# A change to a kernel

A Trainium2 kernel in raw Bass. Each change is traced through the code before it is run; then its result is given, and at the end why.

## The inputs

From the reference program:

~~~python
kernel_name = 'mk_flamingo_gated_d1_seqx_r8_79acd5'
~~~

The reference program's inputs, by name, type and shape:

~~~text
x: float32 [2, 512, 128]
ctx_1024: float32 [2, 154, 128]
g_xattn: float32 [1]
g_ffn: float32 [1]
L0_xattn_Wq: float32 [128, 128]
L0_xattn_Wk: float32 [128, 128]
L0_xattn_Wv: float32 [128, 128]
L0_xattn_Wo: float32 [128, 128]
L0_ffn_Wr: float32 [128, 8]
L0_ffn_W1: float32 [8, 128, 512]
L0_ffn_b1: float32 [8, 512]
L0_ffn_W2: float32 [8, 512, 128]
L0_ffn_b2: float32 [8, 128]
~~~

## The kernel

This version passes the check below. Parts that the changes do not touch are left out, as marked.

~~~python
from contextlib import ExitStack
import concourse.bass as bass
from concourse import mybir
F32 = mybir.dt.float32
F32R = mybir.dt.float32r
BF16 = mybir.dt.bfloat16
F16 = mybir.dt.float16
U32 = mybir.dt.uint32
ALU = mybir.AluOpType
ACT = mybir.ActivationFunctionType
AX = mybir.AxisListType
P = 128
B, S, D = 2, 512, 128
C = 154
H, HD = 16, 8
T = B * S
NT = T // P
QT = S // P
C1 = C - P
CP = P + 32
Q1 = S - P
E, F = 8, 512
FC = F // P
TOPK = 2
# ... lines 25 to 30 stand in the diff
NEG = -1e30
EPS = 1e-5
FAR = 8192.0
NG = 4 * B
VW = 32
SPLIT_FIRST = 4
ON_CHIP = 2
# ... lines 38 to 42 left out
def build(nc, x, ctxT, gx, gf, wqT, wkT, wvT, woT, wr, w1, b1T, w2, b2T, out):
    with ExitStack() as stack:
        def sb(name, shape, dt=F32):
            return stack.enter_context(nc.sbuf_tensor(name, shape, dt))
        def psum(name, shape, dt=F32):
# ... lines 48 to 55 stand in the diff
        WR = sb("WR", [P, E])
        W1 = sb("W1", [P, 2, F])
        B1 = sb("B1", [P, E, FC])
        W2 = sb("W2", [P, 2, FC, D])
        B2 = sb("B2", [P, E])
        G = sb("G", [P, 2])
        zeros = sb("zeros", [P, D])
        slot0 = sb("slot0", [P, ROW])
        identf = sb("identf", [P, P])
        identb = sb("identb", [P, P], BF16)
        identr = sb("identr", [P, P], F32R)
        head_mask = sb("head_mask", [P, 4, 4])
        block_mask = sb("block_mask", [P, 4])
        minus_raw = sb("minus_raw", [P, 4, 2])
        minus_one = sb("minus_one", [P, 1])
        pack_q = sb("pack_q", [P, 2, 4, 4, 4, HD], F32R)
        mask_q = sb("mask_q", [P, 4, P], BF16)
        mask_k1 = sb("mask_k1", [P, 32], BF16)
        upto = sb("upto", [P, P], BF16)
# ... lines 75 to 81 stand in the diff
        rstd = sb("rstd", [P, NT])
        shift = sb("shift", [P, NT])
        xn_all = sb("xn_all", [P, 2 * NT * D])
        xn = xn_all[:, 0:NT * D].rearrange("p (n d) -> p n d", n=NT)
        xnT = xn_all[:, NT * D:2 * NT * D].rearrange("p (b q) -> p b q", b=B)
        q_all = sb("q_all", [P, 2 * B * S], F32R)
        qT = q_all[:, :].rearrange("p (w b q) -> p w b q", w=2, b=B)
        kT = sb("kT", [P, B, CP])
        kT_part = sb("kT_part", [P, 2, B, CP], F32R)
        shared = sb("shared", [P, B * H * C + B * 4 * P], F32R)
        kTr = shared[:, 0:B * H * C].rearrange("p (b h k) -> p b h k", b=B, h=H)
        q_pack_all = sb("q_pack_all", [P, 4 * B * S], F32R)
        q_pack = q_pack_all[:, :].rearrange("p (i b q) -> p i b q", i=4, b=B)
        pack_k = q_pack_all[:, 0:2 * 4 * P].rearrange("p (w i j s d) -> p w i j s d", w=2, i=4, j=4, s=4)
        w1_all = sb("w1_all", [P, E * 2 * F], F32R)
        k_pack = w1_all[:, SPLIT_FIRST * 2 * F:SPLIT_FIRST * 2 * F + 4 * B * CP].rearrange(
            "p (i b k) -> p i b k", i=4, b=B)
        k1 = shared[:, B * H * C:B * H * C + B * 4 * P].rearrange("p (b i j k) -> p b i j k", b=B, i=4, j=4)
        late = sb("late", [P, 2 * B * H * VW + 2 * S])
        v_all = late[:, 0:2 * B * H * VW]
        v0 = v_all[:, 0:B * H * VW].rearrange("p (b h d) -> p b h d", b=B, h=H)
        v1 = v_all[:, B * H * VW:2 * B * H * VW].rearrange("p (b i j d) -> p b i j d", b=B, i=4, j=4)
        top = sb("top", [P, QT, H, 4 * HD], F32R)
        p0_all = sb("p0_all", [P, 2 * 4 * S])
        p0 = p0_all[:, :].rearrange("p (t j q) -> p t j q", t=2, j=4)
        p1 = sb("p1", [P, 2, Q1])
        parts_all = sb("parts_all", [P, E * ST * ROW], F32R)
# ... lines 109 to 111 left out
        w_late = p0_all[:, :].rearrange("p (e w f) -> p e w f", e=E - SPLIT_FIRST, w=2)
        oT = late[:, 2 * B * H * VW:2 * B * H * VW + 2 * S].rearrange("p (t q) -> p t q", t=2)
        inv = sb("inv", [P, NG, QT, 4])
        attn = sb("attn", [P, QT, 4, 4, HD])
        attnT = CT[:, :, :].rearrange("p b k -> p (b k)")
        gate = sb("gate", [P, 2])
        x1 = X
        rows = sb("rows", [P, NT, ROW])
# ... lines 120 to 125 left out
        given = sb("given", [P, NT, E])
        logits = sb("logits", [P, NT, E])
        best = sb("best", [P, NT, E])
        best_at = sb("best_at", [P, NT, E], U32)
# ... lines 130 to 137 stand in the diff
        over = sb("over", [P, NT * TOPK])
        slot_of = sb("slot_of", [P, NT * TOPK], U32)
        xs = parts_all[:, :].bitcast(F32).rearrange("p (e n r) -> p e n r", e=E, n=ST)
        slot_f = sb("slot_f", [P, NT * TOPK])
        place_no = sb("place_no", [P, ON_CHIP, CAP])
        half_rows = ON_CHIP * QT * SLOTS
        sel_first = parts_all[:, 0:half_rows].rearrange("p (e t s) -> p e t s", e=ON_CHIP, t=QT)
        sel_last = shared[:, 0:2 * 2 * FC * SLOTS].rearrange("p (e x) -> p e x", e=ON_CHIP)[
            :, :, 0:QT * SLOTS].rearrange("p e (t s) -> p e t s", t=QT)
        rows_part = top[:, :, :, :].rearrange("p t h d -> p (t h d)").rearrange("p (w t d) -> p w t d", w=2, t=NT)
        def sel(e, t):
            return sel_first[:, e, t, :] if t < QT else sel_last[:, e, t - QT, :]
        xsT = q_all[:, 0:2 * 2 * SLOTS].rearrange("p (t w s) -> p t w s", t=2, w=2)
        hT = late[:, 0:2 * FC * SLOTS].rearrange("p (t c s) -> p t c s", t=2, c=FC)
        hT_part = shared[:, 0:2 * 2 * FC * SLOTS].rearrange("p (t w c s) -> p t w c s", t=2, w=2, c=FC)
        w1_part = w1_all[:, :].rearrange("p (e w f) -> p e w f", e=E, w=2)
        w2_low = sb("w2_low", [P, SPLIT_FIRST, 2, FC, D], F32R)
        w2_high = q_pack_all[:, 0:(E - SPLIT_FIRST) * 2 * FC * D].rearrange(
            "p (e w c d) -> p e w c d", e=E - SPLIT_FIRST, w=2, c=FC)
        def gathered(e):
            return ((sc1, av)[e] if e < ON_CHIP else turn[e % 2])[:, 0:SLOTS]
        def w1_whole(e):
            return W1[:, e % 2] if e < SPLIT_FIRST else w_late[:, e - SPLIT_FIRST, 0]
        def w2_whole(e):
            return W2[:, e % 2] if e < SPLIT_FIRST else w_late[:, e - SPLIT_FIRST, 1].rearrange(
                "p (c d) -> p c d", c=FC)
        def w2_part(e):
            return w2_low[:, e] if e < SPLIT_FIRST else w2_high[:, e - SPLIT_FIRST]
        y = p1[:, :, :].rearrange("p t (n d) -> p t n d", d=D)
# ... lines 167 to 174 stand in the diff
        turn = [psum(f"turn{n}", [P, 512]) for n in range(2)]
        x_in = [sem(f"x_in{b}") for b in range(B)]
        ctx_in, ctx_rep, wk_in, wv_in, wq_in, wo_in, small_in = (
            sem(n) for n in ("ctx_in", "ctx_rep", "wk_in", "wv_in", "wq_in", "wo_in", "small_in"))
# ... lines 179 to 181 left out
        consts1, consts2, consts3 = sem("consts1"), sem("consts2"), sem("consts3")
        laid = sem("laid")
        vec_step = sem("vec_step")
        var_ready, rstd_ready, xn_ready = sem("var_ready"), sem("rstd_ready"), sem("xn_ready")
# ... lines 186 to 203 left out
        diff_ready, ediff_ready = sem("diff_ready"), sem("ediff_ready")
        sent = sem("sent")
        shift_ready = sem("shift_ready")
        sel_ready, rows_high, rows_split = sem("sel_ready"), sem("rows_high"), sem("rows_split")
        xs_in = [sem(f"xs_in{e}") for e in range(E)]
        xsT_high = sem("xsT_high")
# ... lines 210 to 225 stand in the diff
        maxima_todo = [(b, qt, *h) for b in range(B) for i in range(4) for qt in range(QT)
                       for h in groups_of_heads(qt) if h[0] // 4 == i]
        shares = (7, 8, 6, 6, 6, 5, 5, 1)
# ... lines 229 to 235 left out
        for g in range(NG + 2):
# ... lines 237 to 240 left out
            turns += [("pack", g + 1)] if g + 1 < NG else []
# ... lines 242 to 248 left out
        def _(sp):
            sp.dma_start(X[:, 0:QT, :], x_d[:, 0:QT, :]).then_inc(x_in[0], 16)
            sp.dma_start(CT[:, :, 0:C], ctxT[:, :, 0:C]).then_inc(ctx_in, 16)
            sp.dma_start(CT[:, :, C:CP], ctxT[:, :, 0:CP - C]).then_inc(ctx_in, 16)
# ... lines 253 to 262 stand in the diff
            sp.dma_start(B1[:, :, :], b1T).then_inc(small_in, 16)
            sp.dma_start(WO[:, :], woT).then_inc(wo_in, 16)
            sp.dma_start(B2[:, :], b2T).then_inc(wo_in, 16)
            for e in range(E):
                if 2 <= e < SPLIT_FIRST:
                    sp.wait_ge(w_split, e - 1)
                if e == SPLIT_FIRST:
                    sp.wait_ge(pv_done, NG - 1)
                if e == SPLIT_FIRST + 2:
# ... lines 272 to 295 stand in the diff
            def step(ins):
                steps[0] += 1
                ins.then_inc(pool_step, 1)
# ... lines 299 to 305 stand in the diff
            step(pool.affine_select(out=identf[:, :], in_=identf[:, :], compare_op=ALU.not_equal, fill=1.0,
                                    base=0, pattern=[[-1, P]], channel_multiplier=1))
            step(pool.affine_select(out=head_mask[:, :, :], in_=head_mask[:, :, :], compare_op=ALU.is_ge,
                                    fill=0.0, base=0, pattern=[[-HD, 4], [-32, 4]], channel_multiplier=1))
            pool.affine_select(out=head_mask[:, :, :], in_=head_mask[:, :, :], compare_op=ALU.is_ge,
                               fill=0.0, base=HD - 1, pattern=[[HD, 4], [32, 4]],
                               channel_multiplier=-1).then_inc(consts1, 1)
            step(pool.memset(minus_raw[:, :, :], 0.0))
            step(pool.affine_select(out=minus_raw[:, :, :], in_=minus_raw[:, :, :], compare_op=ALU.not_equal,
                                    fill=-1.0, base=-3 * HD, pattern=[[-32, 4], [-1, 2]],
                                    channel_multiplier=1))
            def packing(dst, part_of):
                for pair, part in enumerate(part_of):
                    m = dst[:, part, :, :, pair, :]
                    last = pool.affine_select(out=m, in_=m, compare_op=ALU.not_equal, fill=1.0, base=0,
                                              pattern=[[-HD, 4], [-32, 4], [-1, HD]], channel_multiplier=1)
                return last
            def root(tiles, n):
                pool.wait_ge(var_ready, n)
                nc.gpsimd.tensor_tensor(rstd[:, slice(*tiles)], mean_var[:, slice(*tiles), 1],
                                        half[:, slice(*tiles)], ALU.pow).then_inc(rstd_ready, 1)
            step(pool.memset(mask_q[:, :, :], 0.0))
            pool.affine_select(out=mask_q[:, :, :], in_=mask_q[:, :, :], compare_op=ALU.is_ge, fill=NEG,
                               base=0, pattern=[[0, 4], [-1, P]], channel_multiplier=1)
            pool.tensor_copy(identr[:, :], identf[:, :])
            pool.tensor_copy(identb[:, :], identf[:, :]).then_inc(consts2, 1)
            root((0, QT), 1)
            root((QT, NT), 2)
# ... lines 334 to 337 left out
            for b in range(B):
                pool.tensor_copy(CT[:, b, CP:P + 4 * 32].rearrange("p (j k) -> p j k", k=32),
                                 CT[:, b, P:CP].unsqueeze(1).to_broadcast([P, 3, 32])).then_inc(ctx_rep, 1)
            def keys_for_max(b, h0):
                pool.tensor_tensor(kTr[:, b, h0:H],
                                   kT_part[:, 0, b, 0:C].unsqueeze(1).to_broadcast([P, H - h0, C]),
                                   head_mask[:, :, :].rearrange("p i j -> p (i j)")[:, h0:H].unsqueeze(2)
                                   .to_broadcast([P, H - h0, C]), ALU.mult).then_inc(kTr_ready, 1)
# ... lines 346 to 348 left out
            step(pool.memset(v0[:, :, :, HD:HD + 1], 1.0))
            for j in range(4):
                step(pool.memset(v1[32 * j:32 * j + C1, :, :, j, HD:HD + 1], 1.0))
            step(pool.memset(block_mask[:, :], 1.0))
            step(pool.affine_select(out=block_mask[:, :], in_=block_mask[:, :], compare_op=ALU.is_ge,
                                    fill=0.0, base=0, pattern=[[-32, 4]], channel_multiplier=1))
            step(pool.affine_select(out=block_mask[:, :], in_=block_mask[:, :], compare_op=ALU.is_ge,
                                    fill=0.0, base=31, pattern=[[32, 4]], channel_multiplier=-1))
            step(pool.memset(mask_k1[:, :], 0.0))
            for j in range(4):
                m = mask_k1[32 * j:32 * j + 32, :]
                step(pool.affine_select(out=m, in_=m, compare_op=ALU.is_ge, fill=NEG, base=0,
                                        pattern=[[1, 32]], channel_multiplier=-1))
            pool.memset(ones[:, :], 1.0).then_inc(consts3, 1)
            pool.wait_ge(k_packed, 4)
            for b in range(B):
                pool.tensor_tensor(k1[:, b], k_pack[:, :, b, P:CP].unsqueeze(2).to_broadcast([P, 4, 4, 32]),
                                   block_mask[:, :].unsqueeze(1).unsqueeze(3).to_broadcast([P, 4, 4, 32]),
                                   ALU.mult).then_inc(k_ready, 1)
# ... lines 368 to 370 left out
            pool.affine_select(out=upto[:, :], in_=upto[:, :], compare_op=ALU.is_ge, fill=0.0,
                               base=0, pattern=[[1, P]], channel_multiplier=-1)
            pool.iota(expert_no[:, :], pattern=[[1, E]], base=0, channel_multiplier=0,
                      allow_small_or_imprecise_dtypes=True)
            pool.iota(base[:, :, :], pattern=[[CAP, TOPK], [SLOTS, E]], base=-1, channel_multiplier=0,
                      allow_small_or_imprecise_dtypes=True)
# ... lines 377 to 386 stand in the diff
                pool.wait_ge(w_in[e], 32)
                w, part = ((w1_whole(e), w1_part[:, e]), (w2_whole(e), w2_part(e)))[n % 2]
                step(pool.tensor_copy(part[:, 0], w))
                last = pool.tensor_tensor(part[:, 1], w, part[:, 0], ALU.subtract)
                if n % 2:
                    last.then_inc(w_split, 1)
            def later_keys(g):
                pool.wait_ge(sc_free, 3 * g + 2)
                m = p0[:, g % 2, :, 0:P]
                pool.affine_select(out=m, in_=m, compare_op=ALU.is_ge, fill=0.0, base=0,
# ... lines 397 to 402 stand in the diff
                        out=slots, out_offset=bass.IndirectOffsetOnAxis(ap=slot_of[:, c:c + 1], axis=0),
                        in_=rows[:, t, :], in_offset=None,
                        bounds_check=E * SLOTS - 1, oob_is_err=False).then_inc(sent, 16)
# ... lines 406 to 432 stand in the diff
            act.dma_start(WQ[:, :], wqT).then_inc(wq_in, 16)
            def clear(dst, n):
                return act.activation(dst, zeros[:, :].unsqueeze(1).to_broadcast([P, n, D]), ACT.Copy)
            act.wait_ge(zero_ready, 1)
            clear(v_all[:, :], 2 * B * H * VW // D).then_inc(zeroed, 1)
            clear(top[:, :, :, :].rearrange("p t h d -> p (t h d)"), QT * H * 4 * HD // D).then_inc(zeroed, 1)
            act.wait_ge(kv_ps, 1)
            act.activation(kT[:, :, :], sc1[:, 0:B * CP], ACT.Copy).then_inc(kT_ready, 1)
            def turned_rows(b):
                act.wait_ge(xnT_ps, b + 1)
                act.activation(xnT[:, b, :], sc[:, b, :], ACT.Copy).then_inc(xnT_ready, 1)
            def high_queries(b):
                act.wait_ge(q_ps, b + 1)
                act.activation(qT[:, 0, b, :], (sc[:, 2, :], sc1[:, :])[b], ACT.Copy).then_inc(q_high, 1)
# ... lines 447 to 449 left out
            for i in range(4):
                act.wait_ge(k_packed_ps, i + 1)
                act.activation(k_pack[:, i], (sc1, av)[i % 2][:, 0:B * CP].rearrange("p (b k) -> p b k", b=B),
                               ACT.Identity, bias=minus_one[:, :]).then_inc(k_packed, 1)
            def place_values():
                act.wait_ge(kv_ps, 2)
                act.wait_ge(zeroed, 1)
                act.activation(v0[:, :, :, 0:HD],
                               av[:, 0:B * D].rearrange("p (b h d) -> p b h d", b=B, h=H),
                               ACT.Copy).then_inc(v_ready, 1)
                for j in range(4):
                    q = slice(32 * j, 32 * j + C1)
                    last_keys = av[q, B * D:2 * B * D].rearrange("p (b j i d) -> p b j i d", b=B, j=4, i=4)
                    act.activation(v1[q, :, :, j, 0:HD], last_keys[:, :, j], ACT.Copy).then_inc(v_ready, 1)
# ... lines 464 to 466 left out
            def pack(g):
                act.wait_ge(q_packed_ps, g + 1)
                act.activation(q_pack[:, g % 4, g // 4, :], turn[turns.index(("pack", g)) % 2][:, :],
                               ACT.Copy).then_inc(q_packed, 1)
# ... lines 471 to 473 left out
            act.activation(gate[:, :], G[:, :], ACT.Tanh).then_inc(gate_ready, 1)
            def high_weights(e):
                act.wait_ge(w_in[e], 32)
                act.activation(w1_part[:, e, 0], w1_whole(e), ACT.Copy)
                act.activation(w2_part(e)[:, 0], w2_whole(e), ACT.Copy).then_inc(w_high, 1)
            def copy_values(g):
                act.wait_ge(pv_done, g + 1)
# ... lines 481 to 486 stand in the diff
                    act.wait_ge(pv_done, g - 1)
                for pair in range(2):
                    heads = slice(2 * pair, 2 * pair + 2)
                    act.wait_ge(sc_full, 3 * g + pair + 1)
                    act.activation(p0[:, t, heads, :], sc[:, heads, :], ACT.Exp,
                                   scale=SCALE).then_inc(sc_free, 1)
                act.wait_ge(sc_full, 3 * g + 3)
                act.activation(p1[:, t, :], sc1[:, 0:Q1], ACT.Exp, scale=SCALE).then_inc(sc_free, 1)
                if g + 1 < NG:
# ... lines 496 to 501 stand in the diff
                    act.activation(rows[:, t, 0:D], x1[:, t, :], ACT.Identity, bias=shift[:, t:t + 1],
                                   scale=rstd[:, t:t + 1]).then_inc(rows_ready, 1)
            def high_of_rows(k):
# ... lines 505 to 522 stand in the diff
                    act.wait_ge(h_ps, FC * (e - 1))
                act.activation(xsT[:, e % 2, 0, :], gathered(e), ACT.Copy).then_inc(xsT_high, 1)
            def add_bias(e):
# ... lines 526 to 528 left out
                act.activation(yT[:, e % 2, 0:SLOTS], (sc1, av)[e % 2][:, 0:SLOTS], ACT.Identity,
# ... lines 530 to 532 left out
            def hidden(e):
                if e >= 2:
                    act.wait_ge(h_split, 2 * e - 2)
                for c in range(FC):
                    act.wait_ge(h_ps, FC * e + c + 1)
                    act.activation(hT[:, e % 2, c, :], sc[:, c, 0:SLOTS], ACT.Gelu,
                                   bias=B1[:, e, c:c + 1]).then_inc(h_ready, 1)
            for e in range(ON_CHIP):
                high_rows(e)
                hidden(e)
            for e in range(ON_CHIP):
                add_bias(e)
            high_rows(ON_CHIP)
            for e in range(ON_CHIP, E):
                if e + 1 < E:
                    high_rows(e + 1)
                hidden(e)
# ... lines 550 to 562 stand in the diff
            occupied = [None, None]
            def bank(reader=None):
                n = uses[0] % 2
# ... lines 566 to 568 left out
                if reader is None:
                    full[0] += 1
                    reader = (turn_free, full[0])
# ... lines 572 to 575 left out
            pe.matmul(sc1[:, 0:B * CP], WK[:, :], CT[:, :, 0:CP], start=True, stop=True).then_inc(kv_ps, 1)
            def queries(b):
# ... lines 578 to 580 left out
                pe.matmul((sc[:, 2, :], sc1[:, :])[b], WQ[:, :], xnT[:, b, :], start=True,
                          stop=True).then_inc(q_ps, 1)
            def turn_rows(b):
                pe.wait_ge(xn_ready, b + 1)
                for t in range(QT):
                    mm = pe.transpose(sc[:, b, t * P:t * P + P], xn[:, QT * b + t, :], identf[:, :])
# ... lines 587 to 593 left out
            def pack_keys(i):
                if i >= 2:
                    pe.wait_ge(k_packed, i - 1)
                for part in range(2):
                    mm = pe.matmul((sc1, av)[i % 2][:, 0:B * CP],
# ... lines 599 to 672 left out
            def post(k, n):
                tiles = range(*blocks[k])
                here = range(len(tiles))
                if n == 0:
                    pe.wait_ge(turn_free, use_of["fold", tiles[0] // QT * 4 + 3])
# ... lines 678 to 697 left out
                if n == 3:
                    pe.wait_ge(consts3, 2)
# ... lines 700 to 743 left out
            def project_values():
                pe.wait_ge(wv_in, 16)
                pe.wait_ge(ctx_rep, B)
# ... lines 747 to 773 left out
            pe.wait_ge(consts3, 1)
            for g in range(NG + 2):
# ... lines 776 to 794 left out
                if g + 1 < NG:
# ... lines 796 to 799 left out
                if 1 <= g <= NG:
                    values(g - 1)
                maxima(maxima_beside(g, 4))
                if 1 <= g <= NG:
# ... lines 804 to 812 left out
            def gather_on_chip(e, k):
# ... lines 814 to 816 left out
                if k == 0:
                    pe.wait_ge(sc_free, 3 * NG)
                    pe.wait_ge(oT_ready, NG)
                for t in range(*blocks[k]):
# ... lines 821 to 825 left out
            pe.wait_ge(sc_free, 3 * NG)
# ... lines 827 to 830 left out
            gather_on_chip(0, 0)
            gather_on_chip(1, 0)
            post(1, 3)
# ... lines 834 to 840 stand in the diff
                    pe.wait_ge(xsT_ready, e - 1)
                for n in range(ST):
                    m = P if n < ST - 1 else LAST
                    mm = pe.transpose(ps[:, n * P:n * P + m], xs[0:m, e, n, 0:D], identf[0:m, 0:m])
                mm.then_inc(xsT_ps, 1)
            def up(e):
                if e < SPLIT_FIRST:
                    pe.wait_ge(w_split, e + 1)
                else:
                    pe.wait_ge(w_late_split, e - SPLIT_FIRST + 1)
                pe.wait_ge(xsT_ready, e + 1)
                if e == 0:
                    pe.wait_ge(sc_free, 3 * NG)
                for c in range(FC):
                    if e:
                        pe.wait_ge(h_ready, FC * (e - 1) + c + 1)
                    for wp, xp in PRODUCTS:
                        mm = pe.matmul(sc[:, c, 0:SLOTS], w1_part[:, e, wp, c * P:c * P + P],
                                       xsT[:, e % 2, xp, :], start=(wp == xp == 0), stop=(wp == 1))
                    mm.then_inc(h_ps, 1)
            def down(e, chunks=range(FC)):
                ps = (sc1, av)[e % 2][:, 0:SLOTS]
                if e >= 2:
                    pe.wait_ge(y_ready, e - 1)
# ... lines 865 to 872 left out
            def turn_results(e):
                pe.wait_ge(yT_ready, e + 1)
                pe.wait_ge(padded, 1)
                for n in range(ST):
                    mm = pe.transpose((sc1, av)[e % 2][:, n * P:n * P + P], yT[:, e % 2, n * P:n * P + P],
# ... lines 878 to 901 left out
        def _(dve):
            steps, uses, banks, norms = [0], [0], [0], [0]
            def step(ins):
                steps[0] += 1
                ins.then_inc(vec_step, 1)
                dve.wait_ge(vec_step, steps[0])
# ... lines 908 to 914 left out
            def statistics(tiles, src):
                for t in range(*tiles):
                    last = dve.bn_stats(stats[:, t, :], src[:, t, :])
                step(last)
                for t in range(*tiles):
                    last = dve.bn_aggr(mean_var[:, t, :], stats[:, t, :])
                step(last)
                v = mean_var[:, slice(*tiles), 1]
                dve.tensor_scalar(v, v, EPS, None, ALU.add).then_inc(var_ready, 1)
            def layernorm(tiles, src, dst, ready):
                norms[0] += 1
                dve.wait_ge(rstd_ready, norms[0])
                for t in range(*tiles):
                    last = dve.tensor_scalar(dst[:, t, 0:D], src[:, t, :], mean_var[:, t, 0:1],
                                             rstd[:, t:t + 1], ALU.subtract, ALU.mult)
                last.then_inc(ready, 1)
            def maxima(todo):
                for b, qt, h0, nh, keys in todo:
                    ps = bank()
                    dve.tensor_reduce(top[:, qt, h0:h0 + nh, 3 * HD],
                                      ps[:, 0:nh * keys].rearrange("p (h k) -> p h k", h=nh),
                                      AX.X, ALU.max).then_inc(turn_free, 1)
            def normalise(g):
                ps = bank()[:, :].rearrange("p (t j d) -> p t j d", t=QT, j=4)
                step(dve.reciprocal(inv[:, g], ps[:, :, :, HD]))
                dve.tensor_tensor(attn[:, :, g % 4], ps[:, :, :, 0:HD],
                                  inv[:, g].unsqueeze(3).to_broadcast([P, QT, 4, HD]),
                                  ALU.mult).then_inc(turn_free, 1)
# ... lines 943 to 947 left out
            def router(part):
# ... lines 949 to 952 left out
                else:
                    tiles = slice(QT * part, QT * part + QT)
                    if part == 0:
                        dve.tensor_copy(WOR[:, :], ps[:, QT * E:QT * E + E])
                    dve.tensor_tensor(given[:, tiles, :], ps[:, 0:QT * E].rearrange("p (t e) -> p t e", e=E),
                                      std[:, tiles].unsqueeze(2).to_broadcast([P, QT, E]),
                                      ALU.mult).then_inc(turn_free, 1)
                    dve.wait_ge(turn_free, uses[0])
                dve.sem_inc(router_ready, 1)
            def add_attention(k):
                tiles = slice(*blocks[k])
                ps = bank()
                dve.scalar_tensor_tensor(x1[:, tiles, :].rearrange("p t d -> p (t d)"),
                                         ps[:, 0:(tiles.stop - tiles.start) * D], gate[:, 0:1],
                                         X[:, tiles, :].rearrange("p t d -> p (t d)"),
                                         ALU.mult, ALU.add).then_inc(turn_free, 1)
# ... lines 969 to 972 left out
            def row_logits(k):
# ... lines 974 to 976 left out
                dve.scalar_tensor_tensor(logits[:, t0:t1, :], ps[:, 0:(t1 - t0) * E].rearrange("p (t e) -> p t e", e=E),
                                         gate[:, 0:1], given[:, t0:t1, :], ALU.mult, ALU.add).then_inc(turn_free, 1)
                dve.wait_ge(turn_free, uses[0])
            def largest(k):
                for t in range(*blocks[k]):
                    last = dve.max(best[:, t, :], logits[:, t, :])
                return last
            def largest_at(k):
                for t in range(*blocks[k]):
                    last = dve.max_index(best_at[:, t, :], best[:, t, :], logits[:, t, :])
# ... lines 987 to 990 left out
            def mark(k):
                t0, t1 = blocks[k]
                n = t1 - t0
                dve.wait_ge(consts3, 2)
                dve.tensor_tensor(onehot[:, t0:t1].rearrange("p t k e -> p (t k) e"),
                                  expert_no[:, :].unsqueeze(1).to_broadcast([P, n * TOPK, E]),
                                  chosen[:, t0:t1, :].rearrange("p t k -> p (t k)").unsqueeze(2)
                                  .to_broadcast([P, n * TOPK, E]), ALU.is_equal).then_inc(onehot_ready, 1)
# ... lines 999 to 1016 left out
            def choose_and_add(k):
# ... lines 1018 to 1022 left out
                for t in range(*blocks[k]):
                    last = dve.bn_stats(stats[:, t, :], x1[:, t, :])
                step(last)
                chosen_experts(k)
                for t in range(*blocks[k]):
                    last = dve.bn_aggr(mean_var[:, t, :], stats[:, t, :])
# ... lines 1029 to 1031 left out
                dve.tensor_scalar(v, v, EPS, None, ALU.add).then_inc(var_ready, 1)
                places_of_experts(k)
            def select_rows(k, experts):
# ... lines 1035 to 1037 left out
                for t in range(t0, t1):
                    for c in range(TOPK):
                        last = dve.tensor_scalar(part[:, :, t - t0, c * CAP:c * CAP + CAP], place_no[:, experts],
                                                 float(c * CAP), slot_f[:, TOPK * t + c:TOPK * t + c + 1],
                                                 ALU.add, ALU.is_equal)
                last.then_inc(sel_ready, 1)
            def low_of_rows(k):
                tiles = slice(*blocks[k])
# ... lines 1046 to 1048 left out
            def scale_difference(k):
                tiles = slice(*blocks[k])
                dve.tensor_tensor(diff[:, tiles], diff[:, tiles], rstd[:, tiles], ALU.mult).then_inc(diff_ready, 1)
            def place(k):
# ... lines 1053 to 1055 left out
                dve.tensor_tensor(picked[:, cols, :],
                                  ps[:, 0:(t1 - t0) * TOPK * E].rearrange("p (c e) -> p c e", e=E),
                                  onehot[:, t0:t1].rearrange("p t k e -> p (t k) e"),
                                  ALU.mult).then_inc(turn_free, 1)
# ... lines 1060 to 1064 left out
                dve.tensor_tensor(slot_of[:, cols], first[:, cols], over[:, cols],
                                  ALU.add).then_inc(slot_ready, 1)
# ... lines 1067 to 1074 left out
            dve.tensor_reduce(minus_one[:, :], minus_raw[:, :, :], AX.XY, ALU.add).then_inc(minus_ready, 1)
# ... lines 1076 to 1078 left out
            dve.tensor_tensor(kTr[:, 0, 0:FIRST_HEADS],
                              kT_part[:, 0, 0, 0:C].unsqueeze(1).to_broadcast([P, FIRST_HEADS, C]),
                              head_mask[:, :, :].rearrange("p i j -> p (i j)")[:, 0:FIRST_HEADS].unsqueeze(2)
                              .to_broadcast([P, FIRST_HEADS, C]), ALU.mult).then_inc(kTr_first, 1)
# ... lines 1083 to 1101 left out
            for g in range(NG + 2):
# ... lines 1103 to 1110 left out
                if g + 1 < NG:
# ... lines 1112 to 1117 left out
                if g == NG - 2:
                    layernorm(blocks[0], x1, rows, rows_ready)
                    scale_difference(0)
                if g == NG - 1:
                    select_rows(0, slice(0, ON_CHIP))
                if g == 1:
                    dve.wait_ge(rstd_ready, 2)
                    dve.tensor_tensor(std[:, :], mean_var[:, :, 1], rstd[:, :], ALU.mult)
                    dve.tensor_scalar(centre[:, :], identf[:, :], -1.0 / D, None, ALU.add).then_inc(centre_ready, 1)
# ... lines 1127 to 1130 left out
            low_of_rows(0)
            choose_and_add(1)
            place(1)
            dve.wait_ge(rstd_ready, 4)
# ... lines 1135 to 1159 stand in the diff
                    dve.wait_ge(yT_ps, e - 1)
                for c in chunks:
                    dve.wait_ge(h_ready, FC * e + c + 2)
                    h = hT[:, t, c:c + 2, :]
                    step(dve.tensor_copy(hT_part[:, t, 0, c:c + 2, 0:SLOTS], h))
                    dve.tensor_tensor(hT_part[:, t, 1, c:c + 2, 0:SLOTS], h, hT_part[:, t, 0, c:c + 2, 0:SLOTS],
                                      ALU.subtract).then_inc(h_split, 1)
            dve.memset(yT[:, :, SLOTS:ST * P], 0.0).then_inc(padded, 1)
            def low_weights(e):
                dve.wait_ge(w_high, e - SPLIT_FIRST + 1)
# ... lines 1170 to 1217 stand in the diff
    from concourse import bacc
    from concourse.bass_utils import run_bass_kernel_spmd
    woT = np.transpose(np.reshape(L0_xattn_Wo, (D, 4, 4, HD)), (2, 1, 3, 0)).reshape(D, D)
    arrays = {
        "x": np.reshape(x, (T, D)),
# ... lines 1223 to 1231 left out
        "b1T": np.transpose(np.reshape(L0_ffn_b1, (E, FC, P)), (2, 0, 1)),
        "w2": L0_ffn_W2,
        "b2T": np.transpose(L0_ffn_b2),
    }
    nc = bacc.Bacc("TRN2", target_bir_lowering=False, num_devices=1)
    args = []
# ... lines 1238 to 1244 stand in the diff
~~~

## The check

Each version is built for the chip and then run in the instruction-level simulator with its race detector on. The run must end, and the outputs must be finite and agree with the reference within bounds. A version can fail by a data race, a semaphore race, a deadlock, NaN or inf, wrong values, a read of memory that it has not written, or a refusal by the build. The simulator fills memory that was never written with NaN and refuses most reads of bytes that still belong to an earlier tile.

## Change 1, to the kernel above

~~~diff
--- before.py
+++ after.py
@@ -25,6 +25,7 @@
 CAP = max(1, int(T * 1.25 / E))
 SLOTS = TOPK * CAP
 ST = -(-SLOTS // P)
+PLACES = -(-((E - 1) * SLOTS + ST * P) // P) * P
 LAST = SLOTS - (ST - 1) * P
 ROW = 132
 SCALE = float(HD) ** -0.5
@@ -48,8 +49,7 @@
             return stack.enter_context(nc.psum_tensor(name, shape, dt))
         def sem(name):
             return stack.enter_context(nc.semaphore(name))
-        slots = nc.dram_tensor("slots", (E * SLOTS, ROW), F32, kind="Internal").ap()
-        results = nc.dram_tensor("results", (TOPK * T, D), F32, kind="Internal").ap()
+        slots = nc.dram_tensor("slots", (PLACES, ROW), F32, kind="Internal").ap()
         X = sb("X", [P, NT, D])
         CT = sb("CT", [P, B, P + 4 * 32])
         WQ, WK, WV, WO = (sb(n, [P, D]) for n in ("WQ", "WK", "WV", "WO"))
@@ -75,7 +75,7 @@
         ones = sb("ones", [P, P], BF16)
         expert_no = sb("expert_no", [P, E])
         base = sb("base", [P, TOPK, E])
-        choice_row = sb("choice_row", [P, ST])
+        chosen_first = sb("chosen_first", [P, ST])
         half = sb("half", [P, NT])
         stats = sb("stats", [P, NT, 6])
         mean_var = sb("mean_var", [P, NT, 2])
@@ -130,8 +130,8 @@
         chosen = sb("chosen", [P, NT, TOPK])
         onehot = sb("onehot", [P, NT, TOPK, E], BF16)
         diff = sb("diff", [P, NT])
-        ediff = sb("ediff", [P, NT])
-        weight = sb("weight", [P, NT, TOPK])
+        share = sb("share", [P, 3, E, ST])
+        slot_weight = sb("slot_weight", [P, E, ST])
         picked = sb("picked", [P, NT * TOPK, E])
         rank = sb("rank", [P, NT * TOPK])
         first = sb("first", [P, NT * TOPK])
@@ -167,8 +167,6 @@
         gelu_first = sb("gelu_first", [P, 1])
         yT = sb("yT", [P, 2, ST * P])
         result_of = sb("result_of", [P, E, ST], U32)
-        yk = xn_all[:, :].rearrange("p (n k d) -> p n k d", k=TOPK, n=NT)
-        fin = X
         sc = psum("sc", [P, 4, 512])
         sc1 = psum("sc1", [P, 512])
         av = psum("av", [P, 512])
@@ -210,16 +208,12 @@
         xsT_ps, xsT_ready = sem("xsT_ps"), sem("xsT_ready")
         h_ps, h_ready, h_split = sem("h_ps"), sem("h_ready"), sem("h_split")
         yT_ps, yT_ready, y_ps, y_ready = sem("yT_ps"), sem("yT_ready"), sem("y_ps"), sem("y_ready")
-        back = [sem(f"back{n}") for n in range(2)]
-        padded, result_rows = sem("padded"), sem("result_rows")
-        yk_in = [sem(f"yk_in{n}") for n in range(4)]
-        weights_ready, second_ready = sem("weights_ready"), sem("second_ready")
-        fin_ready, stored = sem("fin_ready"), sem("stored")
+        added_first, added_last = sem("added_first"), sem("added_last")
+        padded, weights_ready = sem("padded"), sem("weights_ready")
+        out_begun = sem("out_begun")
         x_d = x.rearrange("(n p) d -> p n d", p=P)
-        out_d = out.rearrange("(n p) d -> p n d", p=P)
-        res_d = results.rearrange("(n p k) d -> p n (k d)", p=P, k=TOPK)
+        out_d = out[0:T, :].rearrange("(n p) d -> p n d", p=P)
         blocks = ((0, QT), (QT, NT))
-        NPIECES = 4
         BESIDE = [(5, 0, 0), (6, 0, 2)]
         BEHIND = [(5, 0, 1), (6, 0, 3)]
         ROUTER = {2: "weights", 3: 0, 5: 1}
@@ -253,10 +247,9 @@
             sp.dma_start(X[:, QT:NT, :], x_d[:, QT:NT, :]).then_inc(x_in[1], 16)
             sp.dma_start(WV[:, :], wvT).then_inc(wv_in, 16)
             sp.wait_ge(zero_ready, 1)
-            sp.dma_start(slots.rearrange("(p n) r -> p n r", p=P),
-                         slot0[:, :].unsqueeze(1).to_broadcast([P, E * SLOTS // P, ROW])).then_inc(laid, 16)
-            sp.dma_start(results.rearrange("(p n) d -> p n d", p=P),
-                         zeros[:, :].unsqueeze(1).to_broadcast([P, TOPK * T // P, D])).then_inc(laid, 16)
+            sp.dma_start(slots.rearrange("(n p) r -> p n r", p=P),
+                         slot0[:, :].unsqueeze(1).to_broadcast([P, PLACES // P, ROW])).then_inc(laid, 16)
+            sp.dma_start(out[T:T + P, :], zeros[:, :]).then_inc(out_begun, 16)
             sp.dma_start(G[:, 0:1], gx.partition_broadcast(P)).then_inc(small_in, 16)
             sp.dma_start(G[:, 1:2], gf.partition_broadcast(P)).then_inc(small_in, 16)
             sp.dma_start(WR[:, :], wr).then_inc(small_in, 16)
@@ -272,24 +265,18 @@
                     sp.wait_ge(pv_done, NG)
                 sp.dma_start(w1_whole(e), w1[e]).then_inc(w_in[e], 16)
                 sp.dma_start(w2_whole(e), w2[e].rearrange("(c p) d -> p c d", p=P)).then_inc(w_in[e], 16)
+            for k in range(len(blocks)):
+                tiles = slice(*blocks[k])
+                sp.wait_ge(var_ready, len(blocks) + k + 1)
+                sp.dma_start(out_d[:, tiles, :], x1[:, tiles, :]).then_inc(out_begun, 16)
             sp.wait_ge(sent, 16 * NT * TOPK)
             sp.wait_ge(xsT_ps, ON_CHIP)
             for e in (ON_CHIP, *range(ON_CHIP), *range(ON_CHIP + 1, E)):
                 r = slice(0, ROW) if e >= ON_CHIP else slice(D, ROW)
-                full = slots[e * SLOTS:e * SLOTS + (ST - 1) * P, r].rearrange("(n p) r -> p n r", p=P)
-                sp.dma_start(xs[:, e, 0:ST - 1, r], full).then_inc(xs_in[e], 16)
-                sp.dma_start(xs[0:LAST, e, ST - 1, r],
-                             slots[e * SLOTS + (ST - 1) * P:(e + 1) * SLOTS, r]).then_inc(xs_in[e], 16)
-            for n in range(2):
-                sp.wait_ge(back[n], 16 * E // 2 * ST)
-            n = NT // NPIECES
-            for c in range(NPIECES):
-                sp.dma_start(yk[:, n * c:n * c + n].rearrange("p n k d -> p n (k d)"),
-                             res_d[:, n * c:n * c + n, :]).then_inc(yk_in[c], 16)
-            for c in range(NPIECES):
-                sp.wait_ge(fin_ready, c + 1)
-                sp.dma_start(out_d[:, n * c:n * c + n, :], fin[:, n * c:n * c + n, :]).then_inc(stored, 16)
-            sp.wait_ge(stored, 16 * NPIECES)
+                sp.dma_start(xs[:, e, :, r], slots[e * SLOTS:e * SLOTS + ST * P, r].rearrange(
+                    "(n p) r -> p n r", p=P)).then_inc(xs_in[e], 16)
+            sp.wait_ge(added_first, 16 * (ST - 1) * E)
+            sp.wait_ge(added_last, 16 * E)
         @block.gpsimd
         def _(pool):
             steps = [0]
@@ -299,7 +286,8 @@
                 pool.wait_ge(pool_step, steps[0])
             pool.memset(zeros[:, :], 0.0)
             step(pool.memset(slot0[:, :], 0.0))
-            step(pool.memset(slot0[:, D:D + 1], FAR))
+            step(pool.iota(slot0[:, D:D + 1], pattern=[[0, 1]], base=T, channel_multiplier=1,
+                           allow_small_or_imprecise_dtypes=True))
             pool.memset(half[:, :], -0.5).then_inc(zero_ready, 1)
             pool.memset(identf[:, :], 0.0)
             step(pool.memset(head_mask[:, :, :], 1.0))
@@ -377,10 +365,10 @@
             pool.iota(place_no[:, :, :], pattern=[[SLOTS, ON_CHIP], [1, CAP]], base=0, channel_multiplier=0,
                       allow_small_or_imprecise_dtypes=True)
             pool.memset(rows[:, :, D:ROW], 0.0)
-            pool.memset(choice_row[:, 0:1], 0.0)
-            step(pool.memset(choice_row[:, 1:ST], 1.0))
-            step(pool.memset(choice_row[0:CAP - P, 1:2], 0.0))
-            pool.iota(rows[:, :, D], pattern=[[TOPK * P, NT]], base=0, channel_multiplier=TOPK,
+            pool.memset(chosen_first[:, 0:1], 1.0)
+            step(pool.memset(chosen_first[:, 1:ST], 0.0))
+            step(pool.memset(chosen_first[0:CAP - P, 1:2], 1.0))
+            pool.iota(rows[:, :, D], pattern=[[P, NT]], base=0, channel_multiplier=1,
                       allow_small_or_imprecise_dtypes=True).then_inc(consts3, 1)
             def split_weights(n):
                 e = n // 2
@@ -397,6 +385,7 @@
                                    pattern=[[0, 4], [1, P]], channel_multiplier=-1).then_inc(masked, 1)
             def send(k, t):
                 pool.wait_ge(slot_ready, k + 1)
+                pool.wait_ge(ediff_ready, k + 1)
                 pool.wait_ge(rows_ready, 1 if k == 0 else 2 + t - QT)
                 for c in range(TOPK * t, TOPK * t + TOPK):
                     nc.gpsimd.indirect_dma_start(
@@ -406,27 +395,33 @@
             for g in range(NG):
                 if g == NG - 1:
                     root(blocks[0], 3)
-                    pool.wait_ge(laid, 32)
-                    pool.wait_ge(consts3, 2)
-                    send(0, 0)
                 later_keys(g)
                 if g < SPLIT_FIRST:
                     split_weights(2 * g)
                     split_weights(2 * g + 1)
-            for t in range(1, QT):
+            pool.wait_ge(laid, 16)
+            pool.wait_ge(consts3, 2)
+            for t in range(QT):
                 send(0, t)
             root(blocks[1], 4)
             for t in range(QT, NT):
                 send(1, t)
+            def add_results(e, n, added):
+                m = P if n < ST - 1 else LAST
+                nc.gpsimd.indirect_dma_start(
+                    out=out, out_offset=bass.IndirectOffsetOnAxis(ap=result_of[0:m, e, n:n + 1], axis=0),
+                    in_=y[0:m, e % 2, n, :], in_offset=None, bounds_check=T + P - 1, oob_is_err=True,
+                    compute_op=ALU.add).then_inc(added, 16)
+            pool.wait_ge(out_begun, 48)
             for e in range(E):
-                pool.wait_ge(result_rows, 2 * e + 2)
                 pool.wait_ge(y_ready, e + 1)
-                for n in range(ST):
-                    m = P if n < ST - 1 else LAST
-                    nc.gpsimd.indirect_dma_start(
-                        out=results, out_offset=bass.IndirectOffsetOnAxis(ap=result_of[0:m, e, n:n + 1], axis=0),
-                        in_=y[0:m, e % 2, n, :], in_offset=None,
-                        bounds_check=TOPK * T - 1, oob_is_err=False).then_inc(back[e % 2], 16)
+                order = range(ST) if e % 2 else range(ST - 1, -1, -1)
+                for i, n in enumerate(order):
+                    if e and i == 0:
+                        pool.wait_ge(added_first, 16 * (ST - 1) * e)
+                    if e and i == 1:
+                        pool.wait_ge(added_last, 16 * e)
+                    add_results(e, n, added_first if i < ST - 1 else added_last)
         @block.scalar
         def _(act):
             act.dma_start(WK[:, :], wkT).then_inc(wk_in, 16)
@@ -481,6 +476,11 @@
                 if g >= 2:
                     act.wait_ge(turn_full, fold_use(g - 2))
                 act.activation(oT[:, g % 2, :], av[:, :], ACT.Copy).then_inc(oT_ready, 1)
+            def exp_of_difference(k):
+                tiles = slice(*blocks[k])
+                act.wait_ge(diff_ready, k + 1)
+                act.wait_ge(consts3, 2)
+                act.activation(rows[:, tiles, D + 1], diff[:, tiles], ACT.Exp).then_inc(ediff_ready, 1)
             for g in range(NG):
                 t = g % 2
                 if g >= 2:
@@ -496,6 +496,8 @@
                     pack(g + 1)
                 if g >= 1:
                     copy_values(g - 1)
+                if g == NG - 1:
+                    exp_of_difference(0)
             def normalised(k):
                 act.wait_ge(shift_ready, 1)
                 for t in range(*blocks[k]):
@@ -505,18 +507,13 @@
                 tiles = slice(*blocks[k])
                 act.wait_ge(rows_ready, 1 + k * QT)
                 act.activation(rows_part[:, 0, tiles, :], rows[:, tiles, 0:D], ACT.Copy).then_inc(rows_high, 1)
-            def exp_of_difference(k):
-                tiles = slice(*blocks[k])
-                act.wait_ge(diff_ready, k + 1)
-                act.activation(ediff[:, tiles], diff[:, tiles], ACT.Exp).then_inc(ediff_ready, 1)
             high_of_rows(0)
             copy_values(NG - 1)
-            exp_of_difference(0)
             for e in range(SPLIT_FIRST, E):
                 high_weights(e)
+            exp_of_difference(1)
             normalised(1)
             high_of_rows(1)
-            exp_of_difference(1)
             def high_rows(e):
                 act.wait_ge(xsT_ps, e + 1)
                 if e >= 2:
@@ -550,13 +547,6 @@
                 if e > ON_CHIP:
                     add_bias(e - 1)
             add_bias(E - 1)
-            n = NT // NPIECES
-            act.wait_ge(weights_ready, 1)
-            for c in range(NPIECES):
-                act.wait_ge(yk_in[c], 16)
-                for t in range(n * c, n * c + n):
-                    last = act.activation(yk[:, t, 1, :], yk[:, t, 1, :], ACT.Copy, scale=weight[:, t, 1:2])
-                last.then_inc(second_ready, 1)
         @block.tensor
         def _(pe):
             uses, full = [0], [0]
@@ -834,7 +824,7 @@
             fill(sc[:, 0, :], 16)
             def gather(e):
                 ps = turn[e % 2]
-                pe.wait_ge(xs_in[e], 32)
+                pe.wait_ge(xs_in[e], 16)
                 if e < ON_CHIP + 2:
                     pe.wait_ge(turn_free, full[0])
                 else:
@@ -1135,25 +1125,35 @@
             last_tiles = slice(*blocks[1])
             dve.scalar_tensor_tensor(shift[:, last_tiles], mean_var[:, last_tiles, 0], -1.0, rstd[:, last_tiles],
                                      ALU.mult, ALU.mult).then_inc(shift_ready, 1)
+            scale_difference(1)
             select_rows(1, slice(0, 1))
-            scale_difference(1)
             low_of_rows(1)
-            def mix():
-                dve.wait_ge(ediff_ready, len(blocks))
-                step(dve.tensor_scalar(weight[:, :, 1], ediff[:, :], 1.0, None, ALU.add))
-                step(dve.reciprocal(diff[:, :], weight[:, :, 1]))
-                step(dve.tensor_scalar(weight[:, :, 0], diff[:, :], gate[:, 1:2], None, ALU.mult))
-                dve.tensor_tensor(weight[:, :, 1], weight[:, :, 0], ediff[:, :], ALU.mult).then_inc(weights_ready, 1)
+            def results_and_weights(batch):
+                for e in range(batch.start, batch.stop):
+                    dve.wait_ge(xs_in[e], 16)
+                second = xs[:, batch, :, D + 1]
+                in_row = [P, batch.stop - batch.start, ST]
+                dve.tensor_copy(result_of[:, batch, :], xs[:, batch, :, D])
+                dve.tensor_scalar(share[:, 0, batch, :], second, 1.0, None, ALU.add)
+                step(dve.tensor_tensor(share[:, 1, batch, :], second,
+                                       chosen_first[:, :].unsqueeze(1).to_broadcast(in_row), ALU.max))
+                step(dve.reciprocal(share[:, 2, batch, :], share[:, 0, batch, :]))
+                dve.scalar_tensor_tensor(slot_weight[:, batch, :], share[:, 1, batch, :], gate[:, 1:2],
+                                         share[:, 2, batch, :], ALU.mult, ALU.mult).then_inc(weights_ready, 1)
             def low_rows(e):
                 dve.wait_ge(xsT_high, e + 1)
                 dve.tensor_tensor(xsT[:, e % 2, 1, :], gathered(e), xsT[:, e % 2, 0, :],
                                   ALU.subtract).then_inc(xsT_ready, 1)
             def results_out(e):
                 dve.wait_ge(y_ps, e + 1)
+                dve.wait_ge(weights_ready, 1 if e <= ON_CHIP else 2)
                 if e >= 2:
-                    dve.wait_ge(back[e % 2], 16 * ST * (e // 2))
-                dve.tensor_copy(y[:, e % 2, :, :], (sc1, av)[e % 2][:, 0:ST * D]
-                                .rearrange("p (n d) -> p n d", d=D)).then_inc(y_ready, 1)
+                    dve.wait_ge(added_first, 16 * (ST - 1) * (e - 1))
+                    dve.wait_ge(added_last, 16 * (e - 1))
+                dve.tensor_tensor(y[:, e % 2, :, :], (sc1, av)[e % 2][:, 0:ST * D]
+                                  .rearrange("p (n d) -> p n d", d=D),
+                                  slot_weight[:, e, :].unsqueeze(2).to_broadcast([P, ST, D]),
+                                  ALU.mult).then_inc(y_ready, 1)
             def split_hidden(e, chunks=range(0, FC, 2)):
                 t = e % 2
                 if e >= 2:
@@ -1170,48 +1170,30 @@
                 dve.tensor_tensor(w1_part[:, e, 1], w1_whole(e), w1_part[:, e, 0], ALU.subtract)
                 dve.tensor_tensor(w2_part(e)[:, 1], w2_whole(e), w2_part(e)[:, 0],
                                   ALU.subtract).then_inc(w_late_split, 1)
-            def rows_of_results(e):
-                dve.wait_ge(xs_in[e], 32)
-                dve.tensor_tensor(result_of[:, e, 0:ST - 1], xs[:, e, 0:ST - 1, D], choice_row[:, 0:ST - 1],
-                                  ALU.add).then_inc(result_rows, 1)
-                dve.tensor_tensor(result_of[0:LAST, e, ST - 1:ST], xs[0:LAST, e, ST - 1, D:D + 1],
-                                  choice_row[0:LAST, ST - 1:ST], ALU.add).then_inc(result_rows, 1)
             low_rows(0)
             select_rows(1, slice(1, 2))
             split_hidden(0, (0,))
             low_rows(1)
             split_hidden(0, (2,))
             split_hidden(1)
-            mix()
+            low_weights(SPLIT_FIRST)
+            low_rows(ON_CHIP)
+            results_and_weights(slice(0, ON_CHIP + 1))
             results_out(0)
-            low_weights(SPLIT_FIRST)
             results_out(1)
-            low_rows(ON_CHIP)
-            for e in range(ON_CHIP):
-                rows_of_results(e)
             low_weights(SPLIT_FIRST + 1)
             for e in range(ON_CHIP, E):
                 if e + 1 < E:
                     low_rows(e + 1)
+                if e == ON_CHIP + 2:
+                    results_and_weights(slice(ON_CHIP + 1, E))
                 if e >= ON_CHIP + 2:
                     results_out(e - 2)
                 split_hidden(e)
-                rows_of_results(e)
                 if e < SPLIT_FIRST:
                     low_weights(e + SPLIT_FIRST - ON_CHIP + 2)
             results_out(E - 2)
             results_out(E - 1)
-            n = NT // NPIECES
-            for c in range(NPIECES):
-                tiles = slice(n * c, n * c + n)
-                dve.wait_ge(yk_in[c], 16)
-                for t in range(n * c, n * c + n):
-                    last = dve.scalar_tensor_tensor(fin[:, t, :], yk[:, t, 0, :], weight[:, t, 0:1],
-                                                    x1[:, t, :], ALU.mult, ALU.add)
-                step(last)
-                dve.wait_ge(second_ready, c + 1)
-                dve.tensor_tensor(fin[:, tiles, :], fin[:, tiles, :], yk[:, tiles, 1, :],
-                                  ALU.add).then_inc(fin_ready, 1)
 def kernel(x, ctx_1024, g_xattn, g_ffn, L0_xattn_Wq, L0_xattn_Wk, L0_xattn_Wv, L0_xattn_Wo,
            L0_ffn_Wr, L0_ffn_W1, L0_ffn_b1, L0_ffn_W2, L0_ffn_b2):
     import numpy as np
@@ -1238,7 +1220,7 @@
     for name, a in arrays.items():
         arrays[name] = a = np.ascontiguousarray(a)
         args.append(nc.dram_tensor(name, a.shape, mybir.dt.from_np(a.dtype), kind="ExternalInput").ap())
-    out = nc.dram_tensor("out", (T, D), F32, kind="ExternalOutput").ap()
+    out = nc.dram_tensor("out", (T + P, D), F32, kind="ExternalOutput").ap()
     build(nc, *args, out)
     done = run_bass_kernel_spmd(nc, [arrays], core_ids=[0])
-    return done.results[0]["out"].reshape(B, S, D)
+    return done.results[0]["out"][0:T].reshape(B, S, D)
~~~

### Trace

1. Hunks in order.
- `PLACES` is new. T=1024, CAP=160, SLOTS=320, ST=3, LAST=64, so PLACES = ceil((2240+384)/128)·128 = 2688.
- `slots` grows to PLACES rows; `results` goes.
- `chosen_first` replaces `choice_row`; `share`, `slot_weight` replace `ediff`, `weight`; `yk`, `fin` go.
- `added_first`, `added_last`, `out_begun` replace `back`, `result_rows`, `yk_in`, `second_ready`, `fin_ready`, `stored`.
- SP: one `laid` DMA; zeros into `out[T:T+P]`; `x1` stored to `out_d` on `var_ready`; one `xs` load per expert; final waits on `added_*`.
- Pool: `slot0[:, D]` = T+p; `rows[:, :, D]` = token number; `send` waits `ediff_ready` and moves after the loop; `add_results` scatter-adds into `out`.
- ACT: `exp_of_difference` writes `rows[:, tiles, D+1]` and moves earlier; the scaling tail goes.
- PE: `xs_in` wait 32→16.
- DVE: `results_and_weights`, weighted `results_out`, reordered tail.
- Host: `out` is (T+P, D).

2. Bounds and first reads. Expert 7 loads rows 2240..2623 < 2688, all laid by the `slot0` broadcast of 21 rows per partition. For e<2 only columns D..131 arrive, and `results_and_weights` reads D and D+1 alone, after `dve.wait_ge(xs_in[e], 16)`. Each `xs_in[e]` now gets one DMA, so 16 means complete. `rows[:, :, D+1]` is zeroed by `pool.memset(rows[:, :, D:ROW], 0.0)`; the `consts3` increment on the following iota reaches 2, and ACT has `act.wait_ge(consts3, 2)` before the Exp. `send` reads the column after `pool.wait_ge(ediff_ready, k + 1)`. These reads are covered.

3. Duplicate indices within one scatter. Slot s starts as T + s mod 128 through `"(n p) r -> p n r"`. One `add_results` covers at most 128 consecutive slots, so its unfilled indices are distinct and lie in 1024..1151 = `bounds_check`. Filled slots hold tokens, and a token picks an expert once. Values are exact integers cast fp32→u32, as `result_of` was before. No repeat occurs.

4. Weights. Second choice: max(ediff, 0)·gate/(1+ediff). First choice: max(ediff, 1), equal to 1 if ediff ≤ 1; the line forming `diff` is left out, but the old `mix` implies second minus first. `chosen_first` is 1 for n=0 and for n=1, p<32, i.e. slots below CAP=160. `step` guards `share[:,0]` and `share[:,1]` before the reciprocal, and a second `step` guards `share[:,2]`. Unfilled slots have ediff 0, finite. The formula matches `mix`.

5. `out_begun`. Three DMAs give 48, and `pool.wait_ge(out_begun, 48)` is the total. `var_ready` 3 comes from `statistics` and 4 from `choose_and_add`, both after `bn_stats` has read `x1` and a `step`; `root(blocks[0], 3)` confirms the numbering. Removing `fin = X` removes the late writer of `x1`. Nothing overtakes the store.

6. Could the moved Exp deadlock? At g=7 ACT waits `diff_ready` 1, given by DVE at g=NG-2 after `rstd_ready` 3, from Pool's `root(blocks[0], 3)` at the head of its g=7, unmoved. The Exp sits at the end of ACT's g=7, after its `sc_free` increments, so `later_keys(7)` is free. For k=1, `scale_difference(1)` follows the `shift_ready` instruction directly and needs only `rstd_ready` 4. Pool's `root(blocks[1], 4)` follows `send(0, ·)`, which needs `ediff_ready` 1 only. DVE's full order at lines 1103–1117 is left out; the printed lines show no cycle.

7. DVE tail. `low_rows(2)` now precedes `results_out(0)`. It needs `xsT_high` 3, from `high_rows(2)` after `add_bias(0)`, `add_bias(1)` and `xsT_ps` 3. If PE issued `gather(2)` after something needing `y_ready` 1, that would cycle; `down` waits `y_ready` only for e≥2. PE's order at lines 878–901 is left out. `results_and_weights(3..7)` at e=4 needs only SP loads. `results_out` waits `weights_ready` 1 for e≤2, 2 after, which also covers the earlier `result_of` copy; `result_of[:, 3:8]` is disjoint from what Pool reads for e≤2.

8. The scatter loop by hand. Name the DMAs A_e, B_e (`added_first`) and C_e (`added_last`).
- e=0, order 2,1,0: no waits; A0, B0, C0 issued. first→32, last→16.
- e=1, order 0,1,2: i=0 waits first≥32, A1 (n=0); i=1 waits last≥16, B1, C1.
- e=2: waits first≥64, A2 (n=2); last≥32.
- e=7: first≥224, last≥112. SP ends at 256 and 128, the totals.
Pool's waits each equal everything issued so far on that semaphore: before A_e, first has 32e outstanding; before B_e, last has 16e. They are exact.

9. What is in flight together on `out`? A_e, B_e, C_e have no wait for one another between them, and A_e runs beside C_{e-1}. Filled rows differ: one expert's tokens are distinct, and C_{e-1}, A_e hold the same choice (n=0 with n=0 first choice, n=2 with n=2 second choice), so tokens differ. Unfilled slots do not differ. For e=0, A0 (slots 256..319) points at 1024+p, p<64; B0 (slots 128..255) and C0 point at 1024+p as well. The mean load per choice is 128 of 160 places, so slots near 128..159 and 288..319 are mostly unfilled. Slots 288..319 map to rows 1056..1087, slots 128..159 to 1024..1055: disjoint for a typical load. C0 is unfilled at slot ≥ load when the first-choice load is under 128; those rows approach 1151 from below, and B0's slots 160..255 are unfilled only when the second load is under 96. For e=1 (base 320 ≡ 64): A1's tail slots map to rows up to 1024+63, C0's tail to rows up to 1151; B1's 128..159 map to 1088..1119, C1's 288..319 to 1120..1151. An overlap arises with modest imbalance: a second load under 128 leaves slots 256+ unfilled, rows 1024+(L−96)..1055 for e=0, which meet B0's unfilled 1024+(L1−128)..1055. With both loads near 128 this overlap is near certain for some expert. Before the change these indices were FAR and dropped by the bounds check.

10. The Trainium skill, "DMA: Bandwidth & Descriptors", states that an accumulating DMA beside another access of the same bytes loses writes unless the earlier semaphore is awaited, even on one ring. The spare rows are discarded by `[0:T]`, so values survive, but the accesses are unordered DRAM read-modify-writes. How finely the detector tracks an indirect destination the Trainium skill does not say.

11. DVE's waits. `results_out(2)` waits first≥32 and last≥16. It follows `results_out(1)`, so A1 can be in flight. A1 is issued only after Pool saw first≥32, so 32 is reached by A0, B0 alone; C1 follows Pool's last≥16. The same holds for e=7 (192, 96). No mixed count meets these waits, and `y[:, e%2]` is free.

12. Weighing. Counts, bounds and values close. The open item is step 9: three unordered accumulating scatters per expert whose unfilled slots share rows 1024..1151 of `out`, with no line closing it, on every schedule. A build refusal of `compute_op=ALU.add` is less likely, since accumulate is allowed from GpSimd; the unseen PE order is a lesser risk. The forecast is a data race on the spare rows of `out`.

Verdict before the run: it fails with a data race (chance of passing: 42 in 100).

### Result

The version failed with a data race.

~~~text
RaceCondition: Single-core race (core 0)
READ(out) without proper synchronization with prior op WRITE(out) that updates added_first to 16, but this READ only waited on added_first >= 0. Both are SDMA packets (numbered per (queue, engine) ring, over the whole run, in the order their producers registered them): prior is packet #16 on SWDGE queue 0 (qPoolDynamic) engine 0; current is packet #17 on SWDGE queue 0 (qPoolDynamic) engine 0: same ring (engine 0), but no packet from #16 up to (not including) #17 carries DMB, and a bit on the later packet itself orders nothing before it. Remedy: DMB on the earlier packet (or one between them) i [cut]
Prior Instruction I-344 :  PL DMACopy out=[dt.float32@out_set:[[128, 1152], [1, 128]]] in=[dt.float32@p1_set+256:[[768, 64], [1, 128]], dt.uint32@result_of_set+2:[[24, 64], [1, 1]], R[Pool_val_1151_342]] queue=qPoolDynamic mode=Copy oob_is_err=True cce_op=AluOpType.add single_packet=False ant_dge_precooked=False  update:S[added_first]+=16
Current Instruction I-347 :  PL DMACopy out=[dt.float32@out_set:[[128, 1152], [1, 128]]] in=[dt.float32@p1_set+128:[[768, 128], [1, 128]], dt.uint32@result_of_set+1:[[24, 128], [1, 1]], R[Pool_val_1151_345]] queue=qPoolDynamic mode=Copy oob_is_err=True cce_op=AluOpType.add single_packet=False ant_dge_precooked=False  update:S[added_first]+=16
~~~

## Trying a fix

Step 9 found it: I-344 is A0 (`p1_set+256`, 64 rows), I-347 is B0 (`p1_set+128`, 128 rows). Packet #17's accumulate reads `out` with `added_first` awaited only to 0. The message's remedy is cut. Each scatter must await every earlier one, C_{e-1} before A_e included.

~~~diff
--- before.py
+++ after.py
@@ -418,7 +418,7 @@
                 order = range(ST) if e % 2 else range(ST - 1, -1, -1)
                 for i, n in enumerate(order):
+                    if e or i:
+                        pool.wait_ge(added_first, 16 * ((ST - 1) * e + i))
                     if e and i == 0:
-                        pool.wait_ge(added_first, 16 * (ST - 1) * e)
-                    if e and i == 1:
                         pool.wait_ge(added_last, 16 * e)
                     add_results(e, n, added_first if i < ST - 1 else added_last)
~~~

For e=0 the waits on `added_first` are 16 and 32; for e=1 they are 32, 48 and 64, with `added_last` at 16. Each equals all increments issued so far, so no two accumulates overlap, whatever rows they name. Totals stay 256 and 128, and the counts DVE awaits remain reachable. Experts after the first were not yet checked; a second fault there, or wrong values, is the remaining risk. Chance of passing: 86 in 100.

The patched version passed the check.

The run confirms that the full chain of waits ends the race with the outputs right; the patched version was not run on a chip. It adds more order than needed, giving up all overlap of the scatters, C_{e-1} beside A_e included. "Each scatter must await every earlier one" is too strong: only scatters that may share a row of `out` need order.

## Why change 1 failed

The rule is in the Trainium skill, "DMA: Bandwidth & Descriptors": an accumulating DMA must await the semaphore of an earlier DMA on the same bytes, even on one ring. Before the change, unfilled slots held `FAR`, dropped by `oob_is_err=False`, and filled ones wrote distinct rows of `results` without accumulating.

On a chip (not run), the lost additions fall in rows that `[0:T]` discards; only the checker objects.

The trace in hindsight. Step 9 decided it: it named the e=0 pair n=2 and n=1 and their shared rows up to 1055. One range in it is off: A0's unfilled rows run to 1087, and it is the rows of B0's slots 128..159 that end at 1055. Its "near certain for some expert" was a guess about expert loads; the run stopped already at expert 0.

On step 10's question, how finely the detector follows an indirect destination, the message prints the destination as all 1152 rows of `out`, and the patched version orders all the scatters into `out`, so its scatters into `out` do not test it. The pass does clear `compute_op=ALU.add` and what steps 4, 6 and 7 had to take from left-out lines (the sign of `diff`, and DVE's and PE's order). No second fault showed.

To carry over. For an accumulating indirect DMA, compute the row of every slot, the spare rows of unfilled slots included, and check that the rows are distinct within the DMA and that any other access that may touch one of them is ordered against it, as by a wait for the earlier one's semaphore.
